# A change to a kernel

A Trainium2 kernel in Tile. Each change is traced through the code before it is run; then its result is given, and at the end why.

## The inputs

From the reference program:

~~~python
kernel_name = 'mk_decoder_preln_d1_seqx_r4_360aa9'
~~~

The reference program's inputs, by name, type and shape:

~~~text
x: float32 [8, 112, 512]
ctx_2048: float32 [8, 375, 512]
L0_attn_Wqkv_w: float32 [1536, 512]
L0_attn_Wqkv_b: float32 [1536]
L0_xattn_ln_w: float32 [512]
L0_xattn_ln_b: float32 [512]
L0_xattn_wq: float32 [2048, 512]
L0_xattn_wq_scale: float32 []
L0_xattn_q_in_scale: float32 [512]
L0_xattn_wqx: float32 [2048, 512]
L0_xattn_wqx_scale: float32 []
L0_xattn_qx_in_scale: float32 [512]
L0_xattn_wk: float32 [1024, 512]
L0_xattn_wk_scale: float32 []
L0_xattn_k_in_scale: float32 [512]
L0_xattn_wv: float32 [1024, 512]
L0_xattn_wv_scale: float32 []
L0_xattn_v_in_scale: float32 [512]
L0_xattn_w_kv_x: float32 [2048, 512]
L0_xattn_qln_w: float32 [128]
L0_xattn_qln_b: float32 [128]
L0_xattn_kln_w: float32 [128]
L0_xattn_kln_b: float32 [128]
L0_xattn_qxln_w: float32 [128]
L0_xattn_qxln_b: float32 [128]
L0_xattn_kxln_w: float32 [128]
L0_xattn_kxln_b: float32 [128]
L0_xattn_wproj: float32 [512, 4096]
L0_xattn_proj_w_scale: float32 []
L0_xattn_proj_in_scale: float32 []
L0_xattn_proj_smooth: float32 [4096]
L0_ffn_w_gate_up: float32 [4096, 512]
L0_ffn_w_proj: float32 [512, 2048]
~~~

## The kernel

This version passes the check below.

~~~python
from contextlib import ExitStack
import ml_dtypes
import numpy as np
import concourse.bass as bass
import concourse.tile as tile
from concourse import mybir
from concourse._compat import with_exitstack
from concourse.masks import make_causal_mask, make_identity
F32 = mybir.dt.float32
F32R = mybir.dt.float32r
BF = mybir.dt.bfloat16
U16 = mybir.dt.uint16
AF = mybir.ActivationFunctionType
ALU = mybir.AluOpType
AX = mybir.AxisListType
P = 128
B, S, H = 8, 112, 512
HB = B // 2
SH = HB * S
KC = H // P
SC, NJ, CJ = 375, 3, 125
LN_EPS = 1e-5
RMS_EPS = float(2.0**-23)
FF = 2048
CLIP = float(np.float32(ml_dtypes.bfloat16(1e-8)))
ISD = float(P) ** -0.5
V_QKB, V_LNW, V_LNB, V_INS, V_HLN, V_SM, V_SC = 0, 8, 12, 16, 32, 40, 72
NV = 78
@with_exitstack
def decoder_layer(
    ctx: ExitStack,
    tc: tile.TileContext,
    x: bass.AP,
    ctxT: bass.AP,
    vecs: bass.AP,
    vbias: bass.AP,
    rope: bass.AP,
    wqkv: bass.AP,
    wattn: bass.AP,
    wgu: bass.AP,
    wdown: bass.AP,
    out: bass.AP,
):
    nc = tc.nc
    const = ctx.enter_context(tc.tile_pool(name="const", bufs=1))
    xpool = ctx.enter_context(tc.tile_pool(name="x", bufs=1))
    wpool = ctx.enter_context(tc.tile_pool(name="w", bufs=12))
    small = ctx.enter_context(tc.tile_pool(name="small", bufs=6))
    banks8 = ctx.enter_context(ExitStack())
    psum = banks8.enter_context(tc.tile_pool(name="psum", bufs=8, space=bass.MemoryType.PSUM))
    attention = ctx.enter_context(ExitStack())
    hlpool = attention.enter_context(tc.tile_pool(name="hl", bufs=32))
    count = [0]
    def uid(s):
        count[0] += 1
        return f"{s}_{count[0]}"
    def ps(tag="ps", bufs=None):
        return psum.tile([P, 512], F32, tag=tag, name=uid(tag), bufs=bufs)
    def pa():
        return ps("pa", 4)
    def sm(n, dt=F32):
        return small.tile([P, n], dt, tag=f"sm{n}", name=uid("sm"))
    def load_w(src, pool=None, tag="w", bufs=None):
        ws = []
        for k in range(KC):
            w = (pool or wpool).tile([P, 512], F32, tag=tag, name=uid(tag), bufs=bufs)
            nc.sync.dma_start(out=w, in_=src[:, k, :])
            ws.append(w)
        return ws
    xs = []
    for b in range(B):
        t = xpool.tile([S, H], F32, tag=f"x{b}", name=f"x{b}")
        xs.append(t)
    for b in range(HB):
        nc.sync.dma_start(out=xs[b], in_=x[b])
    vec = const.tile([P, NV], F32, tag="vec", name="vec")
    nc.sync.dma_start(out=vec, in_=vecs)
    w_qk = [load_w(wqkv[0]), load_w(wqkv[1])]
    tab = const.tile([P, 4, S], F32, tag="tab", name="tab")
    nc.sync.dma_start(out=tab, in_=rope)
    for b in range(HB, B):
        nc.sync.dma_start(out=xs[b], in_=x[b])
    w_v = load_w(wqkv[2])
    vb = const.tile([S, H], F32, tag="vb", name="vb")
    nc.sync.dma_start(out=vb, in_=vbias.partition_broadcast(S))
    ident = const.tile([P, P], F32, tag="ident", name="ident")
    make_identity(nc, ident)
    mask = const.tile([S, S], F32, tag="mask", name="mask")
    make_causal_mask(nc, mask, -10000.0)
    expo = const.tile([P, 16], F32, tag="expo", name="expo")
    nc.gpsimd.memset(expo, -0.5)
    ones1 = const.tile([P, 1], F32, tag="ones1", name="ones1")
    nc.gpsimd.memset(ones1, 1.0)
    gones = const.tile([P, P], BF, tag="gones", name="gones")
    nc.gpsimd.memset(gones, 0.0)
    nc.gpsimd.memset(gones[0:64, 0:64], 1.0 / 128.0)
    nc.gpsimd.memset(gones[64:128, 64:128], 1.0 / 128.0)
    rins = const.tile([P, 16], F32, tag="rins", name="rins")
    nc.vector.reciprocal(rins, vec[:, V_INS : V_INS + 16])
    rsm = const.tile([P, 32], F32, tag="rsm", name="rsm")
    nc.vector.reciprocal(rsm, vec[:, V_SM : V_SM + 32])
    nc.vector.tensor_scalar_mul(rsm[:, 0:16], rsm[:, 0:16], vec[:, V_SC + 2 : V_SC + 3])
    psc = const.tile([P, 1], F32, tag="psc", name="psc")
    nc.vector.tensor_mul(psc, vec[:, V_SC + 5 : V_SC + 6], vec[:, V_SC + 4 : V_SC + 5])
    epsc = const.tile([P, 4], F32, tag="epsc", name="epsc")
    nc.vector.tensor_mul(epsc, vec[:, V_SC : V_SC + 4], vec[:, V_SC : V_SC + 4])
    nc.vector.reciprocal(epsc, epsc)
    nc.vector.tensor_scalar_mul(epsc, epsc, LN_EPS)
    sgn = const.tile([P, 4], F32, tag="sgn", name="sgn")
    nc.vector.tensor_scalar(sgn, vec[:, V_SC : V_SC + 4], 0.0, 2.0, ALU.is_ge, ALU.mult)
    nc.vector.tensor_scalar_add(sgn, sgn, -1.0)
    hln = const.tile([P, 8], F32, tag="hln", name="hln")
    for i, (sg, f) in enumerate(((0, ISD), (None, ISD), (1, 1.0), (None, 1.0), (3, ISD), (None, ISD), (None, 1.0), (None, 1.0))):
        v = vec[:, V_HLN + i : V_HLN + i + 1]
        if sg is None:
            nc.vector.tensor_scalar_mul(hln[:, i : i + 1], v, f)
        else:
            nc.vector.tensor_scalar(hln[:, i : i + 1], v, sgn[:, sg : sg + 1], f, ALU.mult, ALU.mult)
    def col(i):
        return vec[:, i : i + 1]
    def hcol(i):
        return hln[:, i : i + 1]
    def power(ve, n, rows):
        r = sm(n)
        nc.gpsimd.tensor_tensor(r[:rows], ve[:rows], expo[:rows, :n], ALU.pow)
        return r
    def rsqrt(var, n, rows, eps, scale=None):
        ve = sm(n)
        if scale is None:
            nc.vector.tensor_scalar_add(ve[:rows], var, eps)
        else:
            nc.vector.tensor_scalar(ve[:rows], var, scale, eps, ALU.mult, ALU.add)
        return power(ve, n, rows)
    def layernorm(dst, src):
        st = sm(6)
        nc.vector.bn_stats(st[:S], src)
        mv = sm(2)
        nc.vector.bn_aggr(mv[:S], st[:S])
        r = rsqrt(mv[:S, 1:2], 1, S, LN_EPS)
        nc.vector.tensor_scalar(dst, src, mv[:S, 0:1], r[:S], ALU.subtract, ALU.mult)
    def head_stats(parts, groups):
        rows, n = parts[0].shape[0], len(parts)
        mv = small.tile([P, n, 2], F32, tag=f"mv{n}", name=uid("mv"))
        for i, a in enumerate(parts):
            st = sm(6)
            nc.vector.bn_stats(st[:rows], a)
            nc.vector.bn_aggr(mv[:rows, i, :], st[:rows])
        ve = sm(n)
        at = 0
        for m, eps in groups:
            eps = eps if isinstance(eps, float) else eps[:rows]
            nc.vector.tensor_scalar_add(ve[:rows, at : at + m], mv[:rows, at : at + m, 1], eps)
            at += m
        r = power(ve, n, rows)
        nm = sm(n)
        nc.vector.scalar_tensor_tensor(nm[:rows], mv[:rows, :, 0], -1.0, r[:rows], ALU.mult, ALU.mult)
        return r, nm
    def normalise(dst, src, r, nm, i):
        rows = src.shape[0]
        nc.scalar.activation(
            dst, src, AF.Identity, bias=nm[:rows, i : i + 1], scale=r[:rows, i : i + 1]
        )
    def fp8_round(pool, y16, dst, n, last):
        big = pool.tile([P, n], BF, tag="f8m", name=uid("big"))
        nc.scalar.activation(big, y16, AF.Abs, scale=2.0**20)
        nc.vector.tensor_scalar(y16, y16, 448.0, -448.0, ALU.min, ALU.max)
        nc.vector.tensor_scalar(big, big, 448.0 * 2.0**20, 1.5 * 2.0**14, ALU.min, ALU.max)
        t = pool.tile([P, n], F32, tag="f8t", name=uid("f8t"))
        nc.gpsimd.tensor_tensor(t, y16, big, ALU.add)
        last.tensor_tensor(dst, t, big, ALU.subtract)
    def transposed_half(src, half, sink):
        for k in range(KC):
            tp = ps()
            for i in range(HB):
                nc.tensor.transpose(
                    tp[:, i * S : (i + 1) * S], src[i][:, k * P : (k + 1) * P], ident[:S, :S]
                )
            sink(k, tp[:, :SH])
    raws, split = {}, {}
    def load_step(s, what):
        raws[s, what] = load_w(wattn[s, what])
    def split_chunk(s, what, k):
        w = raws[s, what][k]
        hi = hlpool.tile([P, 512], F32R, tag="hl", name=uid("hi"))
        lo = hlpool.tile([P, 512], F32R, tag="hl", name=uid("lo"))
        if what == 2:
            nc.scalar.copy(hi, w)
            nc.gpsimd.tensor_tensor(lo, w, hi.bitcast(F32), ALU.subtract)
        else:
            if what == 0:
                cuts = [(slice(0, 512), 0 if s < 4 else 3)]
            else:
                cuts = [(slice(0, 256), 1), (slice(256, 512), 2)]
            for cut, m in cuts:
                c = col(V_INS + 4 * m + k)
                nc.scalar.activation(hi[:, cut], w[:, cut], AF.Copy, scale=c)
                nc.vector.scalar_tensor_tensor(
                    lo[:, cut], w[:, cut], c, hi[:, cut].bitcast(F32), ALU.mult, ALU.subtract
                )
        split.setdefault((s, what), []).append((hi, lo))
    HALVES = [(h % 32 + 16) % 32 for h in range(32)]
    with ExitStack() as st:
        a1 = st.enter_context(tc.tile_pool(name="a1", bufs=1))
        a2 = st.enter_context(tc.tile_pool(name="a2", bufs=2))
        hT = a1.tile([P, KC, B * S], F32, tag="hT", name="hT")
        for half in range(2):
            hs = []
            for i in range(HB):
                h = a2.tile([S, H], F32, tag="h", name=uid("h"), bufs=4)
                layernorm(h, xs[half * HB + i])
                hs.append(h)
            cols = slice(half * SH, (half + 1) * SH)
            transposed_half(hs, half, lambda k, tp: nc.scalar.copy(hT[:, k, cols], tp))
        qk = {}
        def project_qk(half, oc):
            pq = ps()
            for k in range(KC):
                nc.tensor.matmul(
                    pq[:, :SH],
                    lhsT=w_qk[oc // 4][k][:, (oc % 4) * P : (oc % 4 + 1) * P],
                    rhs=hT[:, k, half * SH : (half + 1) * SH],
                    start=(k == 0),
                    stop=(k == KC - 1),
                )
            qb = a2.tile([P, HB, S], F32, tag="qb", name=uid("qb"))
            nc.scalar.activation(
                qb.rearrange("p b s -> p (b s)"), pq[:, :SH], AF.Identity, bias=col(V_QKB + oc)
            )
            sw = a2.tile([P, HB, S], F32, tag="sw", name=uid("sw"))
            nc.vector.stream_shuffle(
                sw.rearrange("p b s -> p (b s)"), qb.rearrange("p b s -> p (b s)"), HALVES
            )
            t = 2 * (oc // 4)
            c = tab[:, t : t + 1, :].to_broadcast([P, HB, S])
            s = tab[:, t + 1 : t + 2, :].to_broadcast([P, HB, S])
            d = a1.tile([P, HB, S], F32, tag=f"qk{half}_{oc}", name=f"qk{half}_{oc}")
            nc.gpsimd.tensor_tensor(qb, qb, c, ALU.mult)
            nc.vector.tensor_tensor(sw, sw, s, ALU.mult)
            nc.gpsimd.tensor_tensor(d, qb, sw, ALU.add)
            qk[half, oc] = d
        def scores(b):
            half, i = divmod(b, HB)
            pv = ps()
            for k in range(KC):
                nc.tensor.matmul(
                    pv[:S, :],
                    lhsT=hT[:, k, b * S : (b + 1) * S],
                    rhs=w_v[k],
                    start=(k == 0),
                    stop=(k == KC - 1),
                )
            v = a2.tile([S, 16, 33], F32, tag="v", name=uid("v"))
            nc.gpsimd.memset(v[:, :, 32:33], 1.0)
            nc.vector.tensor_tensor(
                v[:, :, 0:32],
                pv[:S, :].rearrange("p (h d) -> p h d", d=32),
                vb.rearrange("p (h d) -> p h d", d=32),
                ALU.add,
            )
            banks = [ps() for _ in range(4)]
            for oc in range(4):
                for r in range(4):
                    rows = slice(32 * r, 32 * r + 32)
                    nc.tensor.matmul(
                        banks[r][:S, oc * S : (oc + 1) * S],
                        lhsT=qk[half, oc][rows, i, :],
                        rhs=qk[half, 4 + oc][rows, i, :],
                        start=True,
                        stop=True,
                    )
            ps_ = []
            for r in range(4):
                p = a2.tile([S, 4, S], F32, tag="p", name=uid("p"), bufs=6)
                nc.vector.tensor_tensor(
                    p,
                    banks[r][:S, :SH].rearrange("p (h t) -> p h t", t=S),
                    mask.rearrange("p (o t) -> p o t", o=1).to_broadcast([S, 4, S]),
                    ALU.add,
                )
                nm = sm(4)
                nc.vector.tensor_reduce(nm[:S], p, AX.X, ALU.max, negate=True)
                nc.gpsimd.tensor_tensor(
                    p, p, nm[:S].rearrange("p (h o) -> p h o", o=1).to_broadcast([S, 4, S]), ALU.add
                )
                nc.scalar.activation(p, p, AF.Exp)
                ps_.append(p)
            return v, ps_
        def turned(b, v, ps_):
            pts = []
            for r in range(4):
                tp = ps()
                for oc in range(4):
                    nc.tensor.transpose(
                        tp[:S, oc * S : (oc + 1) * S], ps_[r][:, oc, :], ident[:S, :S]
                    )
                pt = a2.tile([S, 4, S], F32, tag="pt", name=uid("pt"), bufs=4)
                src = tp[:S, :SH].rearrange("p (h t) -> p h t", t=S)
                if r % 2:
                    nc.vector.tensor_copy(pt, src)
                else:
                    nc.scalar.copy(pt, src)
                pts.append(pt)
            return v, pts
        def attended(b, v, pts):
            for g in range(2):
                po = ps()
                for j in range(8):
                    h = 8 * g + j
                    nc.tensor.matmul(
                        po[:S, 33 * j : 33 * j + 33],
                        lhsT=pts[h % 4][:, h // 4, :],
                        rhs=v[:, h, :],
                        start=True,
                        stop=True,
                    )
                po3 = po[:S, : 8 * 33].rearrange("p (h d) -> p h d", d=33)
                ri = sm(8)
                ri3 = ri[:S].rearrange("p (h o) -> p h o", o=1)
                nc.vector.reciprocal(ri3, po3[:, :, 32:33])
                o = a2.tile([S, 8, 32], F32, tag="o", name=uid("o"))
                nc.vector.tensor_tensor(
                    o, po3[:, :, 0:32], ri3.to_broadcast([S, 8, 32]), ALU.mult
                )
                xg = xs[b][:, g * 256 : (g + 1) * 256]
                nc.gpsimd.tensor_tensor(xg, xg, o.rearrange("p h d -> p (h d)"), ALU.add)
        for half in range(2):
            for oc in (0, 4, 1, 5, 2, 6, 3, 7):
                project_qk(half, oc)
        load_step(0, 0)
        load_step(0, 1)
        wait = None
        for b in range(B + 1):
            if 3 <= b < 7:
                split_chunk(0, 0, b - 3)
                split_chunk(0, 1, b - 3)
            elif b == 7:
                load_step(0, 2)
            pts = turned(b - 1, *wait) if wait else None
            wait = scores(b) if b < B else None
            if pts:
                attended(b - 1, *pts)
    with ExitStack() as outer:
        q1 = outer.enter_context(tc.tile_pool(name="q1", bufs=1))
        w2 = outer.enter_context(tc.tile_pool(name="w2", bufs=2))
        xqx16 = q1.tile([P, KC, B * S], BF, tag="xqx16", name="xqx16")
        def both(out_, lhsT, parts, cut, first, last):
            for i, part in enumerate(parts):
                nc.tensor.matmul(
                    out_, lhsT=lhsT, rhs=part[:, cut], start=first and i == 0, stop=last and i == 1
                )
        def project_out(s, b, cq):
            po = ps()
            for j in range(4):
                both(po[:S, :], cq[:, j * S : (j + 1) * S], split[s, 2][j], slice(0, 512), j == 0, j == 3)
            nc.vector.scalar_tensor_tensor(xs[b], po[:S, :], psc[:S], xs[b], ALU.mult, ALU.add)
        def quantised(po, head):
            y = w2.tile([P, 4, S], BF, tag="f8y", name=uid("y"))
            nc.vector.tensor_tensor(
                y,
                po[:, :SH].rearrange("p (h s) -> p h s", s=S),
                rsm[:, head : head + 4].rearrange("p (h o) -> p h o", o=1).to_broadcast([P, 4, S]),
                ALU.mult,
            )
            cq = w2.tile([P, SH], F32R, tag="cq", name=uid("cq"))
            fp8_round(w2, y.rearrange("p h s -> p (h s)"), cq, SH, nc.gpsimd)
            return cq
        def project_q(s, b, xq):
            pq = pa()
            for k in range(KC):
                both(
                    pq[:S, :], xq[:, k, b * S : (b + 1) * S], split[s, 0][k], slice(0, 512),
                    k == 0, k == KC - 1,
                )
            return pq
        def turn_q(q, ln, pool):
            tp = ps()
            for j in range(4):
                nc.tensor.transpose(
                    tp[:, j * S : (j + 1) * S], q[:, j * P : (j + 1) * P], ident[:S, :S]
                )
            qT = pool.tile([P, SH], F32, tag="qT", name=uid("qT"))
            nc.scalar.activation(qT, tp[:, :SH], AF.Identity, bias=hcol(ln + 1), scale=hcol(ln))
            return qT
        def run(first, stages, extra, early):
            project, normed, turn, score, weigh, turn_p, attend = stages
            items = [(first + c, b) for c in range(4) for b in range(B)]
            n = len(items)
            at = {}
            for i in range(n + 3):
                if i < n:
                    s, b = items[i]
                    extra(s, b)
                    at[i] = project(s, b)
                if 0 <= i - 3 < n:
                    project_out(*items[i - 3], at.pop(i - 3))
                if 0 <= i - 2 < n:
                    t2 = turn_p(at[i - 2])
                if 0 <= i - 1 < n:
                    t = turn(at[i - 1])
                if i < n and early:
                    at[i] = normed(at[i])
                if 0 <= i - 2 < n:
                    at[i - 2] = quantised(attend(t2), 4 * items[i - 2][0])
                if 0 <= i - 1 < n:
                    at[i - 1] = weigh(score(t))
                if i < n and not early:
                    at[i] = normed(at[i])
        with ExitStack() as st:
            s1 = st.enter_context(tc.tile_pool(name="s1", bufs=1))
            xq = [s1.tile([P, KC, B * S], F32R, tag=f"xq{m}", name=f"xq{m}") for m in range(3)]
            with ExitStack() as st0:
                s0 = st0.enter_context(tc.tile_pool(name="s0", bufs=2))
                for half in range(2):
                    hs = []
                    for i in range(HB):
                        h = s0.tile([S, H], F32, tag="h", name=uid("h"), bufs=4)
                        layernorm(h, xs[half * HB + i])
                        layernorm(h, h)
                        hs.append(h)
                    cols = slice(half * SH, (half + 1) * SH)
                    def quantise(k, tp):
                        ln = s0.tile([P, SH], F32, tag="ln", name=uid("ln"))
                        nc.vector.tensor_scalar(
                            ln, tp, col(V_LNW + k), col(V_LNB + k), ALU.mult, ALU.add
                        )
                        for m in range(4):
                            y = s0.tile([P, SH], BF, tag="y", name=uid("y"), bufs=4)
                            nc.scalar.activation(
                                y, ln, AF.Copy, scale=rins[:, 4 * m + k : 4 * m + k + 1]
                            )
                            dst = (xq[m] if m < 3 else xqx16)[:, k, cols]
                            fp8_round(s0, y, dst, SH, nc.vector)
                    transposed_half(hs, half, quantise)
            s2 = st.enter_context(tc.tile_pool(name="s2", bufs=2))
            banks8.close()
            psum = outer.enter_context(tc.tile_pool(name="psum4", bufs=4, space=bass.MemoryType.PSUM))
            def project(s, b):
                pq = project_q(s, b, xq[0])
                pkv = pa()
                for m in range(2):
                    for k in range(KC):
                        both(
                            pkv[:S, m * 256 : (m + 1) * 256],
                            xq[1 + m][:, k, b * S : (b + 1) * S],
                            split[s, 1][k],
                            slice(m * 256, (m + 1) * 256),
                            k == 0,
                            k == KC - 1,
                        )
                r, nm = head_stats(
                    [pq[:S, j * P : (j + 1) * P] for j in range(4)]
                    + [pkv[:S, j * P : (j + 1) * P] for j in range(2)],
                    [(4, epsc[:, 0:1]), (2, epsc[:, 1:2])],
                )
                return pq, pkv, r, nm
            def normed(a):
                pq, pkv, r, nm = a
                q = s2.tile([S, 512], F32, tag="q", name=uid("q"))
                kk = s2.tile([S, 256], F32, tag="k", name=uid("k"))
                v = s2.tile([S, 256], F32, tag="v", name=uid("v"), bufs=3)
                for j in range(4):
                    normalise(q[:, j * P : (j + 1) * P], pq[:S, j * P : (j + 1) * P], r, nm, j)
                for j in range(2):
                    normalise(kk[:, j * P : (j + 1) * P], pkv[:S, j * P : (j + 1) * P], r, nm, 4 + j)
                nc.scalar.copy(v, pkv[:S, 256:512])
                return q, kk, v
            def turn(a):
                q, kk, v = a
                qT = turn_q(q, 0, s2)
                tp = ps()
                for j in range(2):
                    nc.tensor.transpose(
                        tp[:, j * S : (j + 1) * S], kk[:, j * P : (j + 1) * P], ident[:S, :S]
                    )
                kT = s2.tile([P, 2 * S], F32, tag="kT", name=uid("kT"))
                nc.vector.tensor_scalar(kT, tp[:, : 2 * S], hcol(2), hcol(3), ALU.mult, ALU.add)
                return qT, kT, v
            def score(a):
                qT, kT, v = a
                pp = ps()
                for j in range(4):
                    nc.tensor.matmul(
                        pp[:S, j * S : (j + 1) * S],
                        lhsT=qT[:, j * S : (j + 1) * S],
                        rhs=kT[:, (j // 2) * S : (j // 2 + 1) * S],
                        start=True,
                        stop=True,
                    )
                nm = sm(4)
                nc.vector.tensor_reduce(
                    nm[:S], pp[:S, :SH].rearrange("p (h t) -> p h t", t=S), AX.X, ALU.max, negate=True
                )
                p = s2.tile([S, 4, S], F32, tag="p", name=uid("p"))
                sums = sm(4)
                for j in range(4):
                    nc.scalar.activation(
                        p[:, j, :], pp[:S, j * S : (j + 1) * S], AF.Exp,
                        bias=nm[:S, j : j + 1], accum_out=sums[:S, j : j + 1],
                    )
                return p, sums, v
            def weigh(a):
                p, sums, v = a
                ri = sm(4)
                nc.vector.reciprocal(ri[:S], sums[:S])
                bc = ri[:S].rearrange("p (h o) -> p h o", o=1).to_broadcast([S, 4, p.shape[2]])
                nc.gpsimd.tensor_tensor(p, p, bc, ALU.mult)
                return p, v
            def turn_p(a):
                p, v = a
                tp = ps()
                for j in range(4):
                    nc.tensor.transpose(tp[:S, j * S : (j + 1) * S], p[:, j, :], ident[:S, :S])
                pT = s2.tile([S, SH], F32, tag="pT", name=uid("pT"))
                nc.scalar.copy(pT, tp[:S, :SH])
                return pT, v
            def attend(a):
                pT, v = a
                po = ps()
                for g in range(2):
                    nc.tensor.matmul(
                        po[:, g * 2 * S : (g + 1) * 2 * S],
                        lhsT=v[:, g * P : (g + 1) * P],
                        rhs=pT[:, g * 2 * S : (g + 1) * 2 * S],
                        start=True,
                        stop=True,
                    )
                return po
            def extra(s, b):
                if b == 0:
                    if s:
                        for k in range(KC):
                            split_chunk(s, 1, k)
                elif b <= 2:
                    if b == 1:
                        load_step(s + 1, 0)
                        if s < 3:
                            load_step(s + 1, 1)
                    for k in range(2 * b - 2, 2 * b):
                        split_chunk(s, 2, k)
                elif b == 3:
                    load_step(s + 1, 2)
                else:
                    split_chunk(s + 1, 0, b - 4)
            run(0, (project, normed, turn, score, weigh, turn_p, attend), extra, False)
        with ExitStack() as st:
            s1 = st.enter_context(tc.tile_pool(name="c1", bufs=1))
            s2 = st.enter_context(tc.tile_pool(name="c2", bufs=2))
            cts, wx = {}, {}
            def load_ct(i):
                t = s1.tile([P, KC, SC], F32, tag="ct", name=uid("ct"), bufs=2)
                nc.sync.dma_start(out=t, in_=ctxT[i % B])
                cts[i] = t
            wx[4] = load_w(wattn[4, 1], s1, "wx", 8)
            load_ct(0)
            xqx = s1.tile([P, KC, B * S], F32R, tag="xqx", name="xqx")
            for b in range(B):
                cols = slice(b * S, (b + 1) * S)
                nc.vector.tensor_copy(xqx[:, :, cols], xqx16[:, :, cols])
            def project(s, b):
                pq = project_q(s, b, xqx)
                ct = cts.pop((s - 4) * B + b)
                pkvs = []
                for j in range(NJ):
                    pkv = pa()
                    for k in range(KC):
                        nc.tensor.matmul(
                            pkv[:CJ, :],
                            lhsT=ct[:, k, j * CJ : (j + 1) * CJ],
                            rhs=wx[s][k],
                            start=(k == 0),
                            stop=(k == KC - 1),
                        )
                    pkvs.append(pkv)
                q = head_stats([pq[:S, j * P : (j + 1) * P] for j in range(4)], [(4, epsc[:, 3:4])])
                kv = head_stats(
                    [pkvs[j][:CJ, g * P : (g + 1) * P] for j in range(NJ) for g in range(2)],
                    [(6, LN_EPS)],
                )
                return pq, pkvs, q, kv
            def normed(a):
                pq, pkvs, qn, kn = a
                q = s2.tile([S, 512], F32, tag="q", name=uid("q"))
                kx = s2.tile([CJ, NJ, 256], F32, tag="k", name=uid("k"), bufs=1)
                vx = s2.tile([CJ, NJ, 256], F32, tag="v", name=uid("v"), bufs=3)
                for j in range(4):
                    normalise(q[:, j * P : (j + 1) * P], pq[:S, j * P : (j + 1) * P], *qn, j)
                for j in range(NJ):
                    for g in range(2):
                        cut = slice(g * P, (g + 1) * P)
                        normalise(kx[:, j, cut], pkvs[j][:CJ, cut], *kn, 2 * j + g)
                    nc.scalar.copy(vx[:, j, :], pkvs[j][:CJ, 256:512])
                return q, kx, vx
            def turn(a):
                q, kx, vx = a
                qT = turn_q(q, 4, s2)
                kT = s2.tile([P, 2, SC], F32, tag="kT", name=uid("kT"))
                for g in range(2):
                    tp = ps()
                    for j in range(NJ):
                        nc.tensor.transpose(
                            tp[:, j * CJ : (j + 1) * CJ],
                            kx[:, j, g * P : (g + 1) * P],
                            ident[:CJ, :CJ],
                        )
                    nc.vector.tensor_scalar(kT[:, g, :], tp[:, :SC], hcol(6), hcol(7), ALU.mult, ALU.add)
                return qT, kT, vx
            def score(a):
                qT, kT, vx = a
                p = s2.tile([S, 4, SC], F32, tag="p", name=uid("p"), bufs=1)
                sums = sm(4)
                for j in range(4):
                    pp = ps()
                    nc.tensor.matmul(
                        pp[:S, :SC],
                        lhsT=qT[:, j * S : (j + 1) * S],
                        rhs=kT[:, j // 2, :],
                        start=True,
                        stop=True,
                    )
                    nm = sm(1)
                    nc.vector.tensor_reduce(nm[:S], pp[:S, :SC], AX.X, ALU.max, negate=True)
                    nc.scalar.activation(
                        p[:, j, :], pp[:S, :SC], AF.Exp, bias=nm[:S], accum_out=sums[:S, j : j + 1]
                    )
                return p, sums, vx
            def turn_p(a):
                p, vx = a
                pT = s2.tile([CJ, NJ, SH], F32, tag="pT", name=uid("pT"), bufs=1)
                for j in range(NJ):
                    tp = ps()
                    for h in range(4):
                        nc.tensor.transpose(
                            tp[:CJ, h * S : (h + 1) * S],
                            p[:, h, j * CJ : (j + 1) * CJ],
                            ident[:S, :S],
                        )
                    nc.scalar.copy(pT[:, j, :], tp[:CJ, :SH])
                return pT, vx
            def attend(a):
                pT, vx = a
                po = ps()
                for g in range(2):
                    for j in range(NJ):
                        nc.tensor.matmul(
                            po[:, g * 2 * S : (g + 1) * 2 * S],
                            lhsT=vx[:, j, g * P : (g + 1) * P],
                            rhs=pT[:, j, g * 2 * S : (g + 1) * 2 * S],
                            start=(j == 0),
                            stop=(j == NJ - 1),
                        )
                return po
            def extra(s, b):
                i = (s - 4) * B + b + 1
                if i < 4 * B:
                    load_ct(i)
                if b <= 2 and b:
                    for k in range(2 * b - 2, 2 * b):
                        split_chunk(s, 2, k)
                if s == 7:
                    return
                if b == 1:
                    load_step(s + 1, 0)
                elif b == 3:
                    load_step(s + 1, 2)
                elif b >= 4:
                    split_chunk(s + 1, 0, b - 4)
                    if b == 4:
                        wx[s + 1] = load_w(wattn[s + 1, 1], s1, "wx", 8)
            run(4, (project, normed, turn, score, weigh, turn_p, attend), extra, True)
    attention.close()
    psum = ctx.enter_context(tc.tile_pool(name="psum8", bufs=8, space=bass.MemoryType.PSUM))
    f1 = ctx.enter_context(tc.tile_pool(name="f1", bufs=1))
    f2 = ctx.enter_context(tc.tile_pool(name="f2", bufs=2))
    NU = FF // 256
    def ternary(w, dst):
        wh = f2.tile([P, 512], BF, tag="tw", name=uid("tw"))
        nc.scalar.activation(wh, w, AF.Copy, scale=0.5)
        aw = f2.tile([P, 512], BF, tag="ta", name=uid("ta"))
        nc.scalar.activation(aw, w, AF.Abs)
        pg = ps()
        nc.tensor.matmul(pg, lhsT=gones, rhs=aw, start=True, stop=True)
        g = f2.tile([P, 512], BF, tag="tg", name=uid("tg"))
        nc.vector.tensor_scalar_max(g, pg, CLIP / 2.0)
        th = f2.tile([P, 512], BF, tag="th", name=uid("th"))
        nc.vector.tensor_tensor(th, g, aw, ALU.is_lt)
        nc.vector.tensor_tensor(th, th, g, ALU.mult)
        nc.vector.scalar_tensor_tensor(
            th.bitcast(U16), wh.bitcast(U16), 0x8000, th.bitcast(U16),
            ALU.bitwise_and, ALU.bitwise_or,
        )
        nc.gpsimd.tensor_tensor(th, th, wh, ALU.subtract)
        nc.gpsimd.tensor_tensor(th, th, wh, ALU.add)
        nc.scalar.activation(dst, th, AF.Copy, scale=2.0)
    order = []
    for u in range(NU):
        order.append(("gu", u))
        if u % 2:
            order.append(("down", u // 2))
    loaded = [0]
    fraws = {}
    def load_next():
        if loaded[0] < len(order):
            what, i = order[loaded[0]]
            loaded[0] += 1
            fraws[what, i] = load_w(wgu[i] if what == "gu" else wdown[i])
    for _ in range(3):
        load_next()
    def weights(what, i):
        d = f2.tile([P, 4, 512], F32R, tag=f"wf_{what}", name=uid("wf"))
        for k, w in enumerate(fraws.pop((what, i))):
            ternary(w, d[:, k, :])
        load_next()
        return d
    def parted(pool, tag, src, dst):
        nc.scalar.copy(dst[0], src)
        nc.vector.tensor_tensor(dst[1], src, dst[0].bitcast(F32), ALU.subtract)
    wg = weights("gu", 0)
    hT = [f1.tile([P, KC, B * S], F32R, tag=f"h3T{m}", name=f"h3T{m}") for m in range(2)]
    for half in range(2):
        hs = []
        for i in range(HB):
            h = f2.tile([S, H], F32, tag="h", name=uid("h"), bufs=4)
            layernorm(h, xs[half * HB + i])
            hs.append(h)
        cols = slice(half * SH, (half + 1) * SH)
        transposed_half(
            hs, half, lambda k, tp: parted(f2, "h", tp, [hT[0][:, k, cols], hT[1][:, k, cols]])
        )
    sq = f1.tile([P, B * S], F32, tag="sq", name="sq")
    ys = [f1.tile([S, H], F32, tag=f"y{b}", name=f"y{b}") for b in range(B)]
    hid = None
    for u in range(NU):
        wcur = wg
        if u % 2 == 0:
            hid = [f2.tile([P, 4, B * S], F32R, tag=f"hid{m}", name=uid("hid")) for m in range(2)]
            wg = weights("gu", u + 1)
        else:
            wd = weights("down", u // 2)
        for blk in range(2):
            for half in range(2):
                cols = slice(half * SH, (half + 1) * SH)
                pair = []
                for m in range(2):
                    pp = ps()
                    for k in range(KC):
                        for part in range(2):
                            nc.tensor.matmul(
                                pp[:, :SH],
                                lhsT=wcur[:, k, m * 256 + blk * P : m * 256 + (blk + 1) * P],
                                rhs=hT[part][:, k, cols],
                                start=(k == 0 and part == 0),
                                stop=(k == KC - 1 and part == 1),
                            )
                    pair.append(pp)
                d = f2.tile([P, SH], F32, tag="sg", name=uid("sg"))
                nc.scalar.activation(d, pair[0][:, :SH], AF.Silu)
                nc.vector.tensor_tensor(d, d, pair[1][:, :SH], ALU.mult)
                parted(f2, "hid", d, [t[:, 2 * (u % 2) + blk, cols] for t in hid])
                if u == 0 and blk == 0:
                    nc.scalar.activation(sq[:, cols], d, AF.Square)
                else:
                    s2_ = f2.tile([P, SH], F32, tag="s2", name=uid("s2"))
                    nc.scalar.activation(s2_, d, AF.Square)
                    nc.gpsimd.tensor_tensor(sq[:, cols], sq[:, cols], s2_, ALU.add)
        if u % 2:
            if u + 1 < NU:
                wg = weights("gu", u + 1)
            last = u == NU - 1
            if last:
                pr = ps()
                for b in range(B):
                    nc.tensor.matmul(
                        pr[:S, b : b + 1],
                        lhsT=sq[:, b * S : (b + 1) * S],
                        rhs=ones1,
                        start=True,
                        stop=True,
                    )
                rstd = rsqrt(pr[:S, 0:B], B, S, RMS_EPS, 1.0 / FF)
            for b in range(B):
                po = ps()
                for k in range(4):
                    for part in range(2):
                        nc.tensor.matmul(
                            po[:S, :],
                            lhsT=hid[part][:, k, b * S : (b + 1) * S],
                            rhs=wd[:, k, :],
                            start=(k == 0 and part == 0),
                            stop=(k == 3 and part == 1),
                        )
                if u == 1:
                    nc.vector.tensor_copy(ys[b], po[:S, :])
                else:
                    nc.vector.tensor_tensor(ys[b], ys[b], po[:S, :], ALU.add)
                if last:
                    nc.vector.scalar_tensor_tensor(
                        ys[b], ys[b], rstd[:S, b : b + 1], xs[b], ALU.mult, ALU.add
                    )
                    nc.sync.dma_start(out=out[b], in_=ys[b])
def kernel(**inputs):
    import concourse.bacc as bacc
    from concourse.bass_utils import run_bass_kernel_spmd
    a = {k: np.asarray(v) for k, v in inputs.items()}
    def X(name):
        return a["L0_xattn_" + name]
    def columns(v):
        return v.reshape(-1, P).T
    def by_input(w):
        return w.reshape(-1, 512, KC, P).transpose(0, 3, 2, 1)
    def by_output(w):
        return w.reshape(512, -1, 4, P).transpose(1, 3, 2, 0)
    def beside(k, v):
        return np.concatenate([k.reshape(-1, 256, 512), v.reshape(-1, 256, 512)], 1).reshape(-1, 512)
    qkvb = a["L0_attn_Wqkv_b"]
    vecs = np.concatenate(
        [columns(qkvb[:1024]), columns(X("ln_w")), columns(X("ln_b"))]
        + [columns(X(n + "_in_scale")) for n in ("q", "k", "v", "qx")]
        + [columns(X(n)) for n in ("qln_w", "qln_b", "kln_w", "kln_b")]
        + [columns(X(n)) for n in ("qxln_w", "qxln_b", "kxln_w", "kxln_b")]
        + [columns(X("proj_smooth"))]
        + [
            np.broadcast_to(X(n).reshape(1, 1), (P, 1))
            for n in ("wq_scale", "wk_scale", "wv_scale", "wqx_scale", "proj_w_scale", "proj_in_scale")
        ],
        axis=1,
    )
    wq, wqx, wp = by_input(X("wq")), by_input(X("wqx")), by_output(X("wproj"))
    kv = by_input(beside(X("wk"), X("wv")))
    kvx = by_input(beside(X("w_kv_x")[:1024], X("w_kv_x")[1024:]))
    wattn = np.concatenate(
        [np.stack([wq, kv, wp[:4]], 1), np.stack([wqx, kvx, wp[4:]], 1)], 0
    )
    gu = a["L0_ffn_w_gate_up"]
    inv = np.float32(1.0) / np.float32(10000.0) ** (np.arange(0, 32, 2, dtype=np.float32) / np.float32(32))
    ang = np.outer(np.arange(S, dtype=np.float32), inv)
    cos, sin = np.cos(ang).T, np.sin(ang).T
    c, s = np.tile(np.concatenate([cos, cos]), (4, 1)), np.tile(np.concatenate([-sin, sin]), (4, 1))
    ks = np.float32(1.0 / np.sqrt(32.0))
    rope = np.stack([c, s, c * ks, s * ks], 1).astype(np.float32)
    arrays = {
        "x": a["x"],
        "ctxT": a["ctx_2048"].reshape(B, SC, KC, P).transpose(0, 3, 2, 1),
        "vecs": vecs,
        "vbias": qkvb[1024:],
        "rope": rope,
        "wqkv": by_input(a["L0_attn_Wqkv_w"]),
        "wattn": wattn,
        "wgu": by_input(beside(gu[:FF], gu[FF:])),
        "wdown": by_output(a["L0_ffn_w_proj"]),
    }
    nc = bacc.Bacc("TRN2", target_bir_lowering=False, num_devices=1)
    sent, args = {}, []
    for name, v in arrays.items():
        v = np.ascontiguousarray(v)
        sent[f"in_{name}"] = v
        args.append(
            nc.dram_tensor(f"in_{name}", v.shape, mybir.dt.from_np(v.dtype), kind="ExternalInput").ap()
        )
    out = nc.dram_tensor("out_0", (B, S, H), F32, kind="ExternalOutput").ap()
    with tile.TileContext(nc) as tc:
        decoder_layer(tc, *args, out)
    return run_bass_kernel_spmd(nc, [sent], core_ids=[0]).results[0]["out_0"]
~~~

## The check

Each version is built for the chip and then run in the instruction-level simulator with its race detector on. The run must end, and the outputs must be finite and agree with the reference within bounds. A version can fail by a data race, a semaphore race, a deadlock, NaN or inf, wrong values, a read of memory that it has not written, or a refusal by the build. The simulator fills memory that was never written with NaN and refuses most reads of bytes that still belong to an earlier tile. Tile gives a tile its slot at its first write; tiles of one tag take their slots in the order in which the code first writes them, while other ready work may be reordered; a deadlock over slots is found when the kernel is built. The race detector takes semaphore waits and drains, with what follows from them, as order. Queue order serves between TensorE's matmuls and transposes, except in the row-tile case below; on another engine it does not order a compute instruction's write after an earlier compute instruction's read, whatever the distance. It also counts as data races, when nothing orders them, two engines on one PSUM bank and 32-partition quadrant, reads included; two matmuls from different row tiles of one tiling mode into one bank and quadrant; and two Pool instructions in which different Q7 cores both read or both write the same 16 partitions, the cores being counted from each operand's start partition. A wait on an engine's compute instruction covers its earlier compute instructions. Most reads of SBUF or PSUM bytes last written under another tensor's name are refused, padding included.

## Change 1, to the kernel above

~~~diff
--- before.py
+++ after.py
@@ -44,12 +44,15 @@
     nc = tc.nc
     const = ctx.enter_context(tc.tile_pool(name="const", bufs=1))
     xpool = ctx.enter_context(tc.tile_pool(name="x", bufs=1))
-    wpool = ctx.enter_context(tc.tile_pool(name="w", bufs=12))
     small = ctx.enter_context(tc.tile_pool(name="small", bufs=6))
     banks8 = ctx.enter_context(ExitStack())
     psum = banks8.enter_context(tc.tile_pool(name="psum", bufs=8, space=bass.MemoryType.PSUM))
     attention = ctx.enter_context(ExitStack())
-    hlpool = attention.enter_context(tc.tile_pool(name="hl", bufs=32))
+    wpool = attention.enter_context(tc.tile_pool(name="w", bufs=12))
+    hlpool = attention.enter_context(tc.tile_pool(name="hl", bufs=24))
+    own = attention.enter_context(ExitStack())
+    hlkv = own.enter_context(tc.tile_pool(name="hlkv", bufs=12, side="right"))
+    dram = ctx.enter_context(tc.tile_pool(name="dram", bufs=1, space=bass.MemoryType.DRAM))
     count = [0]
     def uid(s):
         count[0] += 1
@@ -181,8 +184,9 @@
         raws[s, what] = load_w(wattn[s, what])
     def split_chunk(s, what, k):
         w = raws[s, what][k]
-        hi = hlpool.tile([P, 512], F32R, tag="hl", name=uid("hi"))
-        lo = hlpool.tile([P, 512], F32R, tag="hl", name=uid("lo"))
+        pool = hlkv if what == 1 else hlpool
+        hi = pool.tile([P, 512], F32R, tag="hl", name=uid("hi"))
+        lo = pool.tile([P, 512], F32R, tag="hl", name=uid("lo"))
         if what == 2:
             nc.scalar.copy(hi, w)
             nc.gpsimd.tensor_tensor(lo, w, hi.bitcast(F32), ALU.subtract)
@@ -198,6 +202,45 @@
                     lo[:, cut], w[:, cut], c, hi[:, cut].bitcast(F32), ALU.mult, ALU.subtract
                 )
         split.setdefault((s, what), []).append((hi, lo))
+    NU = FF // 256
+    done, chunks = {}, []
+    for u in range(NU):
+        for name in [("gu", u)] + ([("down", u // 2)] if u % 2 else []):
+            done[name] = dram.tile([P, 4, 512], BF, tag=f"{name[0]}{name[1]}", name=uid("done"))
+            chunks += [(name, k) for k in range(4)]
+    tpool, tern = [], {}
+    def tern_load(c):
+        (what, i), k = chunks[c]
+        w = tpool[0].tile([P, 512], F32, tag="tr", name=uid("tr"), bufs=4)
+        nc.sync.dma_start(out=w, in_=(wgu if what == "gu" else wdown)[i, :, k, :])
+        tern[c] = w
+    def tern_in(c):
+        w = tern.pop(c)
+        wh = tpool[0].tile([P, 512], BF, tag="tw", name=uid("tw"), bufs=4)
+        nc.scalar.activation(wh, w, AF.Copy, scale=0.5)
+        aw = tpool[0].tile([P, 512], BF, tag="ta", name=uid("ta"), bufs=3)
+        nc.scalar.activation(aw, w, AF.Abs)
+        tern[c] = wh, aw
+    def tern_mid(c):
+        wh, aw = tern.pop(c)
+        pg = ps()
+        nc.tensor.matmul(pg, lhsT=gones, rhs=aw, start=True, stop=True)
+        g = tpool[0].tile([P, 512], BF, tag="tg", name=uid("tg"), bufs=2)
+        nc.vector.tensor_scalar_max(g, pg, CLIP / 2.0)
+        th = tpool[0].tile([P, 512], BF, tag="th", name=uid("th"), bufs=3)
+        nc.vector.tensor_tensor(th, g, aw, ALU.is_lt)
+        nc.vector.tensor_tensor(th, th, g, ALU.mult)
+        nc.vector.scalar_tensor_tensor(
+            th.bitcast(U16), wh.bitcast(U16), 0x8000, th.bitcast(U16),
+            ALU.bitwise_and, ALU.bitwise_or,
+        )
+        tern[c] = wh, th
+    def tern_out(c):
+        wh, th = tern.pop(c)
+        nc.gpsimd.tensor_tensor(th, th, wh, ALU.subtract)
+        nc.gpsimd.tensor_tensor(th, th, wh, ALU.add)
+        name, k = chunks[c]
+        nc.sync.dma_start(out=done[name][:, k, :], in_=th)
     HALVES = [(h % 32 + 16) % 32 for h in range(32)]
     with ExitStack() as st:
         a1 = st.enter_context(tc.tile_pool(name="a1", bufs=1))
@@ -381,7 +424,7 @@
             qT = pool.tile([P, SH], F32, tag="qT", name=uid("qT"))
             nc.scalar.activation(qT, tp[:, :SH], AF.Identity, bias=hcol(ln + 1), scale=hcol(ln))
             return qT
-        def run(first, stages, extra, early):
+        def run(first, stages, extra, early, after=None):
             project, normed, turn, score, weigh, turn_p, attend = stages
             items = [(first + c, b) for c in range(4) for b in range(B)]
             n = len(items)
@@ -405,6 +448,8 @@
                     at[i - 1] = weigh(score(t))
                 if i < n and not early:
                     at[i] = normed(at[i])
+                if after:
+                    after(i)
         with ExitStack() as st:
             s1 = st.enter_context(tc.tile_pool(name="s1", bufs=1))
             xq = [s1.tile([P, KC, B * S], F32R, tag=f"xq{m}", name=f"xq{m}") for m in range(3)]
@@ -528,7 +573,7 @@
             def extra(s, b):
                 if b == 0:
                     if s:
-                        for k in range(KC):
+                        for k in range(2, KC):
                             split_chunk(s, 1, k)
                 elif b <= 2:
                     if b == 1:
@@ -541,10 +586,15 @@
                     load_step(s + 1, 2)
                 else:
                     split_chunk(s + 1, 0, b - 4)
+                    if b == 7 and s < 3:
+                        for k in range(2):
+                            split_chunk(s + 1, 1, k)
             run(0, (project, normed, turn, score, weigh, turn_p, attend), extra, False)
+        own.close()
         with ExitStack() as st:
             s1 = st.enter_context(tc.tile_pool(name="c1", bufs=1))
             s2 = st.enter_context(tc.tile_pool(name="c2", bufs=2))
+            tpool.append(s1)
             cts, wx = {}, {}
             def load_ct(i):
                 t = s1.tile([P, KC, SC], F32, tag="ct", name=uid("ct"), bufs=2)
@@ -552,12 +602,10 @@
                 cts[i] = t
             wx[4] = load_w(wattn[4, 1], s1, "wx", 8)
             load_ct(0)
-            xqx = s1.tile([P, KC, B * S], F32R, tag="xqx", name="xqx")
-            for b in range(B):
-                cols = slice(b * S, (b + 1) * S)
-                nc.vector.tensor_copy(xqx[:, :, cols], xqx16[:, :, cols])
             def project(s, b):
-                pq = project_q(s, b, xqx)
+                xqx = s2.tile([P, KC, S], F32R, tag="xqx", name=uid("xqx"))
+                nc.vector.tensor_copy(xqx, xqx16[:, :, b * S : (b + 1) * S])
+                pq = project_q(s, 0, xqx)
                 ct = cts.pop((s - 4) * B + b)
                 pkvs = []
                 for j in range(NJ):
@@ -666,55 +714,33 @@
                     split_chunk(s + 1, 0, b - 4)
                     if b == 4:
                         wx[s + 1] = load_w(wattn[s + 1, 1], s1, "wx", 8)
-            run(4, (project, normed, turn, score, weigh, turn_p, attend), extra, True)
+            def prepare(i):
+                for stage, lag in ((tern_out, 4), (tern_mid, 3), (tern_in, 2), (tern_load, 0)):
+                    at = i - lag
+                    if 0 <= at < 28:
+                        for c in range(len(chunks) * at // 28, len(chunks) * (at + 1) // 28):
+                            stage(c)
+            run(4, (project, normed, turn, score, weigh, turn_p, attend), extra, True, prepare)
     attention.close()
     psum = ctx.enter_context(tc.tile_pool(name="psum8", bufs=8, space=bass.MemoryType.PSUM))
     f1 = ctx.enter_context(tc.tile_pool(name="f1", bufs=1))
     f2 = ctx.enter_context(tc.tile_pool(name="f2", bufs=2))
-    NU = FF // 256
-    def ternary(w, dst):
-        wh = f2.tile([P, 512], BF, tag="tw", name=uid("tw"))
-        nc.scalar.activation(wh, w, AF.Copy, scale=0.5)
-        aw = f2.tile([P, 512], BF, tag="ta", name=uid("ta"))
-        nc.scalar.activation(aw, w, AF.Abs)
-        pg = ps()
-        nc.tensor.matmul(pg, lhsT=gones, rhs=aw, start=True, stop=True)
-        g = f2.tile([P, 512], BF, tag="tg", name=uid("tg"))
-        nc.vector.tensor_scalar_max(g, pg, CLIP / 2.0)
-        th = f2.tile([P, 512], BF, tag="th", name=uid("th"))
-        nc.vector.tensor_tensor(th, g, aw, ALU.is_lt)
-        nc.vector.tensor_tensor(th, th, g, ALU.mult)
-        nc.vector.scalar_tensor_tensor(
-            th.bitcast(U16), wh.bitcast(U16), 0x8000, th.bitcast(U16),
-            ALU.bitwise_and, ALU.bitwise_or,
-        )
-        nc.gpsimd.tensor_tensor(th, th, wh, ALU.subtract)
-        nc.gpsimd.tensor_tensor(th, th, wh, ALU.add)
-        nc.scalar.activation(dst, th, AF.Copy, scale=2.0)
-    order = []
-    for u in range(NU):
-        order.append(("gu", u))
-        if u % 2:
-            order.append(("down", u // 2))
-    loaded = [0]
-    fraws = {}
-    def load_next():
-        if loaded[0] < len(order):
-            what, i = order[loaded[0]]
-            loaded[0] += 1
-            fraws[what, i] = load_w(wgu[i] if what == "gu" else wdown[i])
-    for _ in range(3):
-        load_next()
-    def weights(what, i):
-        d = f2.tile([P, 4, 512], F32R, tag=f"wf_{what}", name=uid("wf"))
-        for k, w in enumerate(fraws.pop((what, i))):
-            ternary(w, d[:, k, :])
-        load_next()
-        return d
+    wfs = {}
+    def load_wf(what, i):
+        t = f2.tile([P, 4, 512], BF, tag="wh", name=uid("wh"), bufs=4)
+        nc.sync.dma_start(out=t, in_=done[what, i])
+        d = f2.tile([P, 4, 512], F32R, tag=f"wf_{what}", name=uid("wf"), bufs=3 if what == "gu" else 2)
+        if what == "gu":
+            nc.scalar.activation(d, t, AF.Copy, scale=2.0)
+        else:
+            nc.gpsimd.tensor_scalar_mul(d, t, 2.0)
+        wfs[what, i] = d
     def parted(pool, tag, src, dst):
         nc.scalar.copy(dst[0], src)
         nc.vector.tensor_tensor(dst[1], src, dst[0].bitcast(F32), ALU.subtract)
-    wg = weights("gu", 0)
+    for u in range(3):
+        load_wf("gu", u)
+    load_wf("down", 0)
     hT = [f1.tile([P, KC, B * S], F32R, tag=f"h3T{m}", name=f"h3T{m}") for m in range(2)]
     for half in range(2):
         hs = []
@@ -730,12 +756,13 @@
     ys = [f1.tile([S, H], F32, tag=f"y{b}", name=f"y{b}") for b in range(B)]
     hid = None
     for u in range(NU):
-        wcur = wg
+        wcur = wfs.pop(("gu", u))
         if u % 2 == 0:
             hid = [f2.tile([P, 4, B * S], F32R, tag=f"hid{m}", name=uid("hid")) for m in range(2)]
-            wg = weights("gu", u + 1)
         else:
-            wd = weights("down", u // 2)
+            wd = wfs.pop(("down", u // 2))
+            if u + 1 < NU:
+                load_wf("down", u // 2 + 1)
         for blk in range(2):
             for half in range(2):
                 cols = slice(half * SH, (half + 1) * SH)
@@ -762,9 +789,9 @@
                     s2_ = f2.tile([P, SH], F32, tag="s2", name=uid("s2"))
                     nc.scalar.activation(s2_, d, AF.Square)
                     nc.gpsimd.tensor_tensor(sq[:, cols], sq[:, cols], s2_, ALU.add)
+        if u + 3 < NU:
+            load_wf("gu", u + 3)
         if u % 2:
-            if u + 1 < NU:
-                wg = weights("gu", u + 1)
             last = u == NU - 1
             if last:
                 pr = ps()
~~~

### Trace

1. The hunks, in order.
 - Pools: `w` moves under `attention`; `hl` drops 32→24; new `hlkv` (12, right side, inside `own`); new DRAM pool.
 - `split_chunk` routes `what == 1` to `hlkv`.
 - New `done` tiles and `tern_load/in/mid/out`, with tags tr, tw, ta, tg, th and a `ps` bank.
 - `run` gains `after`.
 - `extra` splits (s+1,1) chunks 0,1 at b=7 and chunks 2,3 at the next b=0.
 - `own.close()` after the first run.
 - `xqx` becomes a per-item tile.
 - `prepare(i)` drives the ternary stages.
 - FFN weights come from DRAM through `load_wf`; the old `ternary`/`weights` go.

2. Pool nesting. The left stack is const, x, small, w, hl; the right holds only `hlkv`. `own.close()` pops the right side when nothing else is there. `attention.close()` comes after `outer` has exited, so hl and w are on top. The DRAM pool opened later is in another memory. The second exit of `own` inside `attention` finds it empty. No pool is popped beneath a live one.

3. Space, in bytes, against about 212992 (208 KiB).
 - Common: const 5792, x 16384, small about 1728, w 24576, hl 49152, sum 97632; with hlkv 122208.
 - First attention: a1 43008, a2 39552, total 204768.
 - Quantising: q1 7168, w2 10752, xq 43008, s0 20736, total 203872.
 - Cross: 97632 + 17920 + c1 (ct 12032, wx 16384, ternary tags 20480 = 48896) + c2 40960, total 205408.
 - FFN: 23904 + f1 48640 + f2 (h 8192, wh 16384, gu 24576, down 16384, hid 57344, sg 3584, s2 3584 = 130048), total 202592.
 Every phase leaves over 7 KiB.

4. Can 24 `hl` slots stall? Groups of 8 come in the order (0,0), (0,2), (1,0), (1,2). At s=0, b=4..7, (1,0) takes slots 17–24. At s=1, b=1, (1,2) needs four slots: (0,0) was last read by `project(0,7)`, already issued. At b=4, (2,0) needs the slots of (0,2), last read by `project_out(0,7)` at i=10, which is s=1, b=2. That is earlier. The last handover, (7,2) at s=7 b=1, takes those of (6,0) the same way. The cycle closes at exactly 24.

5. Can `hlkv` stall? (0,1) fills 8 slots in the first attention. At s=0, b=7, (1,1) k=0,1 takes 4, making 12, before `project(0,7)`. At s=1, b=0, k=2,3 needs four: `project(0,7)` is issued by then and frees all of (0,1). `split[1,1]` receives 0,1,2,3 in order and is complete before `project(1,0)` because `extra` precedes `project`. At s=3, `s < 3` stops a split of the unloaded (4,1). The order holds.

6. Raw `w` slots. At s=1, b=1, `load_step(2,0)` and `(2,1)` want 8 slots. (1,0) was split at s=0 b=4..7 and (1,1) by s=1 b=0, so 8 are free while (1,2) holds 4. At b=3, (2,2) follows the splits of (1,2) at b=1,2. Twelve slots suffice.

7. Does `prepare` cover every chunk? `chunks` has 8·4 + 4·4 = 48 entries. Trip 0 gives range(0,1), at=1 gives (1,3), at=14 gives (24,25), at=27 gives (46,48). `tern_out` for at=27 falls at i=31, and `run` goes to i=34. All 48 chunks reach `done`.

8. Slots of the ternary tags; a trip carries at most 2 chunks. Stages run out, mid, in, load.
 - tr: when load(i) writes, in(i-2) has been issued; live are trips i-1 and i, at most 4 of 4.
 - tw: at in, the chunks two trips older have passed out; at most 4 of 4.
 - ta: mid precedes in, leaving at most 2 of 3.
 - th: out precedes mid, leaving at most 2 of 3.
 - tg lives within one call.
 No first write waits on a later reader.

9. Does `pg = ps()` disturb the four `ps` banks? At `after(i)` the attend, score and turn banks have had their readers issued, and the pending projections use `pa`, already consumed under `early`. `tensor_scalar_max` frees `pg` at once. Its operands match the deleted block's: BF matmul on `gones` and `aw`, with a VectorE read from one PSUM input. PSUM sharing is separated by slots.

10. Operands of the moved arithmetic. `th` is SBUF on Pool, with no PSUM operand, as the Trainium skill's PSUM page requires. The two Pool operations cover the same partitions from 0, so each core meets its own data. `tern_out` stores BF to a BF DRAM tile, so the sync queue performs no cast. The DMA page of the Trainium skill says a DMA reading what an earlier one wrote must wait for its semaphore, as a queue does not order them. Here `done[...]` is a pool tile on both sides, and Tile tracks those accesses and emits the wait.

11. Are the values unchanged? Formerly `dst` was 2·th from the same BF `th`; storing BF and then scaling by 2.0 gives the same numbers, exact in F32R. ScalarE and Pool write `d` as F32R, so the matmul operand has a rounding producer. `wgu[i, :, k, :]` is the slice `load_w(wgu[i])` took, and `wdown` has the same (n, P, 4, 512) layout.

12. `xqx` per item: [P, KC, S] is written from `xqx16[:, :, b*S:(b+1)*S]`, then `project_q(s, 0, xqx)` reads columns 0:112. `xqx16` was filled for all 896 columns by m=3 of `quantise`. Two slots serve, as each item's matmuls are issued before the next copy.

13. FFN rotation. gu0..2 fill three slots; after block u, `load_wf("gu", u+3)` takes the slot of u, whose matmuls are issued. The final load is gu7 at u=4. Down: at u=1 down1 takes the second slot; at u=3 down2 takes that of down0, read at u=1; at u=5 down3; at u=7 nothing. Every `wfs.pop` finds its key. The `wh` staging tile is released by its scale operation at once.

14. Weighing. Slot counts are tight but close at 24, 12 and 4; space fits; no value changes. The riskiest new access is the FFN read of `done[what, i]` after four chunk writes. It closes because `nc.sync.dma_start(out=done[name][:, k, :], in_=th)` names the same DRAM pool tile that the load reads. The forecast is a pass, with residual doubt on the right-side pool and the DRAM pool in the builder.

Verdict before the run: it passes the check (chance of passing: 87 in 100).

### Result

The version passed the check. It also gave the right result on a Trainium2 chip.

## Why change 1 passed

A near version produced NaN or inf:

~~~text
NonfiniteError: done_24_176 has 131072 nan elements, 50%
~~~

From that version to this one:

~~~diff
--- before.py
+++ after.py
@@ -718,6 +718,6 @@
                 for stage, lag in ((tern_out, 4), (tern_mid, 3), (tern_in, 2), (tern_load, 0)):
                     at = i - lag
-                    for c in range(3 * at // 2, 3 * (at + 1) // 2):
-                        if 0 <= c < len(chunks):
+                    if 0 <= at < 28:
+                        for c in range(len(chunks) * at // 28, len(chunks) * (at + 1) // 28):
                             stage(c)
             run(4, (project, normed, turn, score, weigh, turn_p, attend), extra, True, prepare)
~~~

The place most easily broken is whether every chunk reaches `done` before `load_wf` reads it. `chunks` has 48 entries. `range(n + 3)` with n = 32 makes i run to 34, and `tern_out` lags by 4, so its `at` can reach only 30.

The near version gave trip `at` the range `3 * at // 2` to `3 * (at + 1) // 2`. At `at` = 30 that is 45 to 46, so the last chunk stored is 45. Its test `0 <= c < len(chunks)` keeps indices legal but does not make the trips suffice. Chunks 46 and 47 are the k = 2 and 3 parts of `("down", 3)`. The message fits exactly: 2·128·512 = 131072 elements, half of a [128, 4, 512] tile. The tile name agrees: `uid` gave 1 to 12 to the tiles of the three earlier `load_w` calls and 13 to 24 to the `done` tiles, so `done_24` is the last of them, `("down", 3)`.

The passing line `range(len(chunks) * at // 28, len(chunks) * (at + 1) // 28)` ends at 48 for `at` = 27, which `tern_out` reaches at i = 31, inside the loop. The deciding rule comes from the code (trips minus lag must cover all chunks) and from the check's NaN fill of unwritten memory.

The trace in hindsight. The forecast was right. Step 7 decided it: it ran `tern_out` to i = 31 against i = 34 and found all 48 chunks stored, the very count the near version misses. Step 14 named the later read of `done[what, i]` as riskiest, which rests on that count. Step 3 has one false number: "small about 1728". Its tags are sm1, sm2, sm4, sm6, sm8, mv4 and mv6, which at 32-byte padding make 256 bytes, times 6 is 1536. Its totals are 192 too high and still fit. Step 3 also left out the self-attention run, about 204.7 thousand bytes, which fits. The result settles the doubts about the right-side pool and the DRAM pool in the builder.

To carry over. When work is spread over a lagged software pipeline into a scratch buffer, compute the last index that the most delayed stage reaches before the loop ends and compare it with the number of items; a guard on the index range does not show coverage.
